# A change to a kernel

A Trainium2 kernel in Tile. Each change is traced through the code before it is run; then its result is given, and at the end why.

## The inputs

From the reference program:

~~~python
kernel_name = 'mk_gnn_preln_d1_gnn_r8_ca77dd'
_drawn_inputs = setup_inputs
def setup_inputs(seed: int=0):
    np.random.seed(seed)
    _w = jnp.asarray
    def _rec_inputs():
        import jax
        import jax.numpy as jnp
        _gk = jax.random.key(seed)
        x = -0.000202 + 1 * jax.random.normal(jax.random.fold_in(_gk, 1), (6250, 128), jnp.float32)
        src = jax.random.randint(jax.random.fold_in(_gk, 2), (200000,), 0, 6250, jnp.int32)
        dst = jnp.minimum((6250 * jax.random.uniform(jax.random.fold_in(_gk, 3), (200000,)) ** 2.0).astype(jnp.int32), 49999)
        _o = jnp.argsort(dst, stable=True)
        src = src[_o]
        dst = dst[_o]
        edge_attr_20 = jax.random.uniform(jax.random.fold_in(_gk, 11), (200000, 20), jnp.float32, 0.0, 1)
        edge_weight1 = jax.random.uniform(jax.random.fold_in(_gk, 13), (200000, 1), jnp.float32, 0.0, 1)
        return (x, src, dst, edge_attr_20, edge_weight1)
    x, src, dst, edge_attr_20, edge_weight1 = _rec_inputs()
    def _L0_gnn_setup():
        import jax, jax.numpy as jnp
        import numpy as np
        N_ATOMS = 6250
        N_PAIRS = 200000
        F = 128
        NF = 128
        RBF = 20
        LOG2 = float(np.log(2.0))
        def shifted_softplus(x):
            return jax.nn.softplus(x) - LOG2
        key = jax.random.key(seed)
        ks = jax.random.split(key, 12)
        inv = lambda n: 1.0 / np.sqrt(n)
        return {'atomic_embedding': jax.random.normal(ks[0], (N_ATOMS, F), jnp.float32), 'pair_indices': jax.random.randint(ks[1], (2, N_PAIRS), 0, N_ATOMS, jnp.int32), 'f_ij': jax.random.uniform(ks[2], (N_PAIRS, RBF), jnp.float32), 'f_ij_cutoff': jax.random.uniform(ks[3], (N_PAIRS, 1), jnp.float32), 'W_in': jax.random.normal(ks[4], (F, NF), jnp.float32) * inv(F), 'W_f1': jax.random.normal(ks[5], (RBF, NF), jnp.float32) * inv(RBF), 'b_f1': jnp.zeros((NF,), jnp.float32), 'W_f2': jax.random.normal(ks[6], (NF, NF), jnp.float32) * inv(NF), 'b_f2': jnp.zeros((NF,), jnp.float32), 'W_o1': jax.random.normal(ks[7], (NF, F), jnp.float32) * inv(NF), 'b_o1': jnp.zeros((F,), jnp.float32), 'W_o2': jax.random.normal(ks[8], (F, F), jnp.float32) * inv(F), 'b_o2': jnp.zeros((F,), jnp.float32)}
    _L0_gnn_all = _L0_gnn_setup()
    _L0_gnn_in = {k: v for k, v in _L0_gnn_all.items() if k in ('W_in', 'W_f1', 'b_f1', 'W_f2', 'b_f2', 'W_o1', 'b_o1', 'W_o2', 'b_o2')}
    del _L0_gnn_all
    return {'x': x, 'src': src, 'dst': dst, 'edge_attr_20': edge_attr_20, 'edge_weight1': edge_weight1, 'L0_gnn_W_in': _L0_gnn_in['W_in'], 'L0_gnn_W_f1': _L0_gnn_in['W_f1'], 'L0_gnn_b_f1': _L0_gnn_in['b_f1'], 'L0_gnn_W_f2': _L0_gnn_in['W_f2'], 'L0_gnn_b_f2': _L0_gnn_in['b_f2'], 'L0_gnn_W_o1': _L0_gnn_in['W_o1'], 'L0_gnn_b_o1': _L0_gnn_in['b_o1'], 'L0_gnn_W_o2': _L0_gnn_in['W_o2'], 'L0_gnn_b_o2': _L0_gnn_in['b_o2']}
def setup_inputs(seed=0):
    import zlib
    import numpy as np
    out = dict(_drawn_inputs(seed))
    spreads = {'L0_gnn_b_f1': (0.0, 0.1),
     'L0_gnn_b_f2': (0.0, 0.1),
     'L0_gnn_b_o1': (0.0, 0.1),
     'L0_gnn_b_o2': (0.0, 0.1)}
    factors = {}
    for name, (base, spread) in spreads.items():
        noise = np.random.default_rng([zlib.crc32(name.encode()), seed]).standard_normal(out[name].shape)
        drawn = base * np.exp(spread * noise) if base else spread * noise
        out[name] = jnp.asarray(drawn.astype(out[name].dtype))
    for name, factor in factors.items():
        out[name] = (out[name] * factor).astype(out[name].dtype)
    return out
~~~

## The kernel

This version passes the check below. Parts that the changes do not touch are left out, as marked.

~~~python
from contextlib import ExitStack
import concourse.bass as bass
import concourse.tile as tile
from concourse import mybir
from concourse._compat import with_exitstack
F32 = mybir.dt.float32
BF16 = mybir.dt.bfloat16
I32 = mybir.dt.int32
I16 = mybir.dt.int16
F16 = mybir.dt.float16
AF = mybir.ActivationFunctionType
ALU = mybir.AluOpType
AX = mybir.AxisListType
PSUM = bass.MemoryType.PSUM
DRAM = bass.MemoryType.DRAM
SP = mybir.EngineType.SP
EPS = 1e-5
P = 128
SC = 1024
# ... lines 20 to 28 stand in the diff
RND = 8
# ... lines 30 to 41 stand in the diff
    "l_scan": (1, "D1"), "l_before": (1, "PE2"), "l_index": (1, "D0"), "l_id": (2, "DR"), "l_place": (4, "PE2"),
    "l_take": (1, "D0"), "l_dg": (0, "AE"), "l_same": (1, "D0"), "l_sum": (1, "PE2"), "l_copy": (1, "L"),
    "l_ji": (1, "DM"), "l_int": (4, "L"),
# ... lines 45 to 48 left out
BIG = 1024
# ... lines 50 to 54 left out
LCAP = 7
LZERO = (9, 11, 13, 41)
PW = 387
MW = 388
# ... lines 59 to 62 left out
HB = 64
NR = 3 * WIN
NACC = 4
# ... lines 66 to 70 left out
def tile_gnn(ctx: ExitStack, tc: tile.TileContext, x, fB, cT, srcT, srcr, srci, dstr, win_, wf1, wf2, bias, bo1c, wo1,
# ... lines 72 to 74 left out
    NP = x.shape[0]
    NB, RB, BE = fB.shape
    EP = NB * BE
    KF = 6 * RB
    K1 = KF + 3
    FE = RB * BE // P
    NSC = EP // SC
    HALF = NSC // 2
    spread = big(NSC)
    NCH = -(-n_edges // P)
    NQ = -(-NCH // 4)
# ... lines 86 to 91 left out
    GN = NP // GRP
# ... lines 93 to 95 left out
    Z2, Z3 = [0, 1, 1, 2, 2, 3, 3, 3, 3, 3], range(14, 44, 3)
    mpq = sorted_quads(NQ)
    mpi = {q: n for n, q in enumerate(mpq)}
# ... lines 99 to 106 stand in the diff
    SR = -(-NS // 2)
    LB, LE = listed(NS) if spread else (0, 0)
    CE = min(128, EP // P) if spread else EP // P
    CB = min(4 * NS + 64, EP // P) if spread else 0
    lend = splain[LE - 1] if LE else 0
    scat = [0] * (NQ + 60)
    for q in splain:
        scat[q + (2 if LB <= plain[q] < LE else 4)] += min(4, NCH - 4 * q)
    NW = -(-(LE - LB) // SW)
    LR = P * NW
    ZL = ACC_R // ZR // P
    wsize = [min(SW, LE - LB - SW * w) for w in range(NW)]
    wend = [splain[LB + SW * w + wsize[w] - 1] for w in range(NW)]
# ... lines 120 to 127 stand in the diff
    dp = ctx.enter_context(tc.tile_pool(name="dp", bufs=1, space=DRAM))
    pg = ctx.enter_context(tc.tile_pool(name="pg", bufs=2))
    edge = ctx.enter_context(ExitStack())
    ld = edge.enter_context(tc.tile_pool(name="ld", bufs=3))
    wk = edge.enter_context(tc.tile_pool(name="wk", bufs=2))
    sp_ = edge.enter_context(tc.tile_pool(name="sp", bufs=4))
    ps = edge.enter_context(tc.tile_pool(name="ps", bufs=2, space=PSUM))
    accs = []
    for k in range(NACC):
# ... lines 137 to 166 left out
    unit2 = cp.tile([P, 2, P], BF16, name="unit2")
    trib = cp.tile([P, P], BF16, name="trib")
# ... lines 169 to 171 left out
    dropT = cp.tile([P, EP // P], BF16, name="dropT")
    exts = []
# ... lines 174 to 176 left out
    mos = []
# ... lines 178 to 207 left out
    def xt_load(g):
        o, T = groups[g]
        t_ = ld.tile([P, 2, P], F32, tag="xt", name="xt", bufs=2)
# ... lines 211 to 242 left out
    def prep_tp(g):
        T = groups[g][1]
        hps = ps.tile([P, 4, P], F32, tag="B", name="hps", bufs=4)
# ... lines 246 to 253 left out
    def prep_mm(g):
        T = groups[g][1]
        xps = ps.tile([P, 4, P], F32, tag="B", name="xps", bufs=4)
# ... lines 257 to 272 left out
    def prep_x3(g):
# ... lines 274 to 276 left out
        nc.vector.tensor_tensor(x3[:, :T, 2], pst[g]["rm"][:, :T], x3[:, :T, 1], op=ALU.subtract)
        tab_write(g)
    def tab_write(g):
        o, T = groups[g]
        nc.sync.dma_start(tab[o * 3:(o + T * P) * 3, :].rearrange("(p t k) f -> p t k f", t=T, k=3),
# ... lines 282 to 292 stand in the diff
        nc.vector.tensor_reduce(fmax[:, b:b + 1], fst[b]["f"], axis=AX.X, op=ALU.max, apply_absolute_value=True)
    def fb_2(b):
        fr = wk.tile([P, FE], F32, tag="fr", name="fr", bufs=1)
        nc.vector.tensor_tensor(fr, fst[b]["f"], fst[b]["f3"][:, 0], op=ALU.subtract)
        fst[b]["fr"] = fr
    def fb_3(b):
        nc.scalar.copy(fst[b]["f3"][:, 1], fst[b]["fr"])
    def fb_4(b):
        f3 = fst[b]["f3"]
# ... lines 302 to 345 left out
    def s1_oh(q):
        if q % 2 == 0:
            rb = loads[q // 2][1]
            oh = wk.tile([P, 512], BF16, tag="oh", name="oh")
# ... lines 350 to 354 left out
    def sb_load(k):
        n = min(2, NS - 2 * k) * SEG
        t_ = ld.tile([P, 2 * SEG], I16, tag="sb", name="sb", bufs=4)
        nc.sync.dma_start(t_[:, :n], src16[k:k + 1, :n].to_broadcast([P, n]))
        sbs[k] = t_
    def plainq(q):
        return q not in mpi and not LB <= plain[q] < LE
    def s1_eq(q):
# ... lines 363 to 369 stand in the diff
                                    v[:, 2 * b * P:2 * (b + 1) * P].rearrange("p (i t) -> p t i", t=2),
                                    srcT_sb[:, n * 4 + 2 * b:n * 4 + 2 * b + 2].unsqueeze(2).to_broadcast([P, 2, P]),
                                    op=ALU.is_equal)
        st[q]["eq"] = eq
# ... lines 374 to 376 left out
    def l_eq(k):
        n = 2 * k
        eq = wk.tile([P, 4, P, 2], BF16, tag="eql", name="eql", bufs=2)
# ... lines 380 to 383 left out
    def l_count(g):
        t = ps.tile([P, 512], F32, tag="B", name="lcnt", bufs=4)
        for k in range(2):
            eq = lst.pop(("eq", 2 * g + k))
# ... lines 388 to 407 left out
        t = ps.tile([P, 512], F32, tag="B", name="lpre", bufs=4)
        nc.tensor.matmul(t[:, 0:1], tri, lst.pop(("tot", w)), start=True, stop=True)
        lst["pre", w] = t
    def l_index(w):
# ... lines 412 to 416 left out
        oh = sp_.tile([P, P + LCAP + 1], BF16, tag="loh", name="loh", bufs=1)
        nc.vector.tensor_scalar(oh[:, :P + LCAP], iotl, pre, None, op0=ALU.is_equal)
        bad = sp_.tile([P, 4 * SW], F32, tag="lbad", name="lbad", bufs=1)[:, :n]
        nc.vector.tensor_scalar(bad, row, float(P), None, op0=ALU.is_gt)
        nc.vector.scalar_tensor_tensor(bad, j, float(LCAP), bad, op0=ALU.is_gt, op1=ALU.max)
# ... lines 422 to 429 left out
    def l_id(w):
        n0 = 4 * (LB + SW * w)
        jd = lst.pop(("jd", w))
        own = sp_.tile([P, LCAP], F32, tag="lown", name="lown", bufs=1)
# ... lines 434 to 440 left out
        nc.vector.tensor_tensor(two[:, :, 1], own, two[:, :, 0], op=ALU.subtract)
        lst["two", w] = two
    def l_place(w):
        t = ps.tile([P, 512], F32, tag="B", name="lid", bufs=4)
        oh, two = lst.pop(("oh", w)), lst.pop(("two", w))
        for k in range(LCAP):
            o = LCAP - 1 - k
            nc.tensor.matmul(t[:, 0:2], oh[:, o:o + P], two[:, k], start=(k == 0), stop=(k == LCAP - 1))
        lst["lid", w] = t
# ... lines 450 to 456 stand in the diff
            nc.sync.dma_start(t_[:, k], accs[k][o:o + P, :])
    def l_start(j):
        mp["L", j] = {"so": idl[:, j:j + 1]}
    def l_dg(j):
        dg = wk.tile([P, P], F32, tag="ldg", name="ldg", bufs=1)
        nc.scalar.mul(dg, idt, idl[:, j:j + 1])
        mp["L", j]["dg"] = dg
    def l_same(j):
        eq = wk.tile([P, P], F32, tag="leq", name="leq", bufs=1)
        nc.vector.tensor_scalar(eq, mp["L", j].pop("row")[:, :P], idl[:, j:j + 1], None, op0=ALU.is_equal)
        mp["L", j]["eq"] = eq
    def l_sum(j):
        t = ps.tile([P, 512], F32, tag="B", name="lsum", bufs=4)
        for k in range(NACC):
            nc.tensor.matmul(t[:, :P], mp["L", j]["eq"], lst["m", j][:, k], start=(k == 0), stop=(k == NACC - 1))
        nc.tensor.matmul(t[:, P:P + 1], mp["L", j]["eq"], wgt, start=True, stop=True)
# ... lines 473 to 480 left out
        nc.vector.scalar_tensor_tensor(jd[:, 1:2], mp["L", j]["os"][:, P:P + 1], wgt2, jd[:, 0:1], op0=ALU.is_lt,
                                       op1=ALU.mult)
# ... lines 483 to 494 left out
            nc.tensor.matmul(xg[:, c, :], st[q]["oh"][a:a + NR, c * P:(c + 1) * P], wn[a:a + NR, c * P // seg_of(q // 2), :],
                             start=True, stop=True)
# ... lines 497 to 522 left out
            pp = ps.tile([P, 2, 256], F32, tag="B", name="pp", bufs=4)
            for c in range(2):
                k = 2 * h + c
                nc.tensor.matmul(pp[:, c, :129], st[q]["eq"][:, k, :], m[:, k, :129], start=True, stop=True)
# ... lines 527 to 566 left out
    def scatter(s, ji, rows=ACC_R):
        k = acc_of(sc_n[0])
        sc_n[0] += 1
        nc.gpsimd.indirect_dma_start(out=accs[k][:rows, :], out_offset=bass.IndirectOffsetOnAxis(ap=ji, axis=0), in_=s,
# ... lines 571 to 576 stand in the diff
        srcf = wk.tile([P, 4 * RKQ], F32, tag="srcf", name="srcf", bufs=1)
        o = 4 * (NS + RKQ * r)
        nc.vector.tensor_scalar(srcf[:, :nc4], srcT_sb[:, o:o + nc4], float(GN // 2), None, op0=ALU.subtract)
        srcf = srcf[:, :nc4]
        cnt = wk.tile([P, 4 * RKQ], F32, tag="cnt", name="cnt", bufs=1)[:, :nc4]
        nc.vector.tensor_scalar(cnt, srcf, 1.0 / GN, 0.5 / GN, op0=ALU.mult, op1=ALU.add)
        nc.vector.tensor_scalar(cnt, cnt, MAGIC, MAGIC, op0=ALU.add, op1=ALU.subtract)
        n = [P, nc4, GRP]
        G = wk.tile([P, 4 * RKQ, GRP], BF16, tag="G", name="G", bufs=1)
# ... lines 586 to 598 stand in the diff
        parts = []
        a = n // (m * w) * m * w
        if a:
            parts.append((0, a, m))
        if a < n:
            parts.append((a, n, (n - a) // w))
        for a, b, c in parts:
            o = ps_t[:, a:b].rearrange("p (j c) -> p j c", c=c * w)
            v = src[:, a:b].rearrange("p (j c) -> p j c", c=c * w)
            for k in range(1, c):
                nc.tensor.matmul(o[:, :, k * w:], onesb, v[:, :, :(c - k) * w], start=False,
                                 stop=(b == n and k == c - 1))
# ... lines 611 to 647 stand in the diff
        for c in range(4):
            nc.vector.tensor_scalar(pm[:, c], iotp, rk[r]["pos"][:, 4 * j + c:4 * j + c + 1], None,
                                    op0=ALU.is_equal)
        mp.setdefault(q, {})["pm"] = pm
    def high(t):
        return t.bitcast(BF16)[:, :, 1::2]
    def part_new(q):
        mp.setdefault(q, {})["pt"] = pg.tile([P, 4, MW], F32, tag="pt", name="pt")
        return mp[q]["pt"]
    def part_rem(q, k):
        pt = mp[q]["pt"]
        a = pt[:, :, (k - 1) * P:k * P]
        nc.vector.tensor_tensor(pt[:, :, k * P:(k + 1) * P], a, high(a), op=ALU.subtract)
        if k == 2:
            del st[q]
    def part_ext(q):
# ... lines 664 to 701 stand in the diff
        nc.scalar.activation(jd[:, 0:1], mp[q]["so"], AF.Identity, bias=off)
        mp[q]["jd"] = jd
# ... lines 704 to 712 stand in the diff
        mp[q]["row"] = t
    def over_eq(q):
        eq = wk.tile([P, P], BF16, tag="oeq", name="oeq", bufs=1)
        nc.vector.tensor_scalar(eq, mp[q].pop("row")[:, :P], mp[q]["so"], None, op0=ALU.is_equal)
# ... lines 717 to 723 stand in the diff
        mp[q]["sum"] = t
    def over_copy(q):
        s = sp_.tile([P, 132], F32, tag="os", name="os", bufs=6)
        nc.scalar.copy(s[:, :P + 4], mp[q].pop("sum")[:, :P + 4])
        mp[q]["os"] = s
    def over_ji(q):
        s, jd = mp[q]["os"], mp[q]["jd"]
        nc.vector.scalar_tensor_tensor(jd[:, 1:2], s[:, P + 3:P + 4], wgt2, jd[:, 0:1], op0=ALU.is_lt, op1=ALU.mult)
    def over_int(q):
        ji = sp_.tile([P, 1], I32, tag="oji", name="oji", bufs=5)
        nc.scalar.activation(ji, mp[q]["jd"][:, 1:2], AF.Identity, bias=trash)
# ... lines 735 to 764 stand in the diff
            else:
                nc.vector.tensor_tensor(v, t[:, :GN], v, op=ALU.add)
    def s3_scatter(q):
        if q in mpi:
# ... lines 769 to 779 left out
    def load_idx(s, lo, hi, tag, **kw):
        dst_sb = pg.tile([HALF, hi - lo], I32, tag=tag, name="dst_sb", **kw)
        nc.sync.dma_start(dst_sb, dstr[s * HALF:(s + 1) * HALF, lo:hi])
        idx[s, lo] = dst_sb
    def c_load(b):
        n = min(4 * CQ, EP // P - 4 * CQ * b)
# ... lines 786 to 793 stand in the diff
        eng.tensor_copy(srcT_sb[:, a:b], late["srci", a])
    def src_rows(tag, cast_tag):
        src_i = pg.tile([SR, SC], I32, tag=tag, name="src_i")
        nc.sync.dma_start(src_i, srci[:SR, :])
# ... lines 798 to 804 stand in the diff
        nc.scalar.preload_act_table_set("natural_log_exp_and_others")
        nc.gpsimd.memset(zero, 0.0)
        nc.gpsimd.iota(iotw, pattern=[[1, GN // 2 + SLOTS]], base=-(GN // 2), channel_multiplier=0, allow_small_or_imprecise_dtypes=True)
        fts = []
        for i in range(2):
            ft_ = cp.tile([P, 2 * SC], BF16, name=f"ft{i}")
# ... lines 811 to 814 left out
        xt_load(0)
        nc.scalar.dma_start(con, consts)
# ... lines 817 to 827 stand in the diff
        for b in (0, HB):
            nc.sync.dma_start(bf[b:b + 3], bias[0:1, :].to_broadcast([3, P]))
        c_load(0)
        base_i = cp.tile([HALF, 2, SC // WSEG], I32, name="base_i")
        base_3 = cp.tile([HALF, 2, SC // WSEG], I32, name="base_3")
        ext = cp.tile([HALF, 6], F32, name="ext")
# ... lines 834 to 836 left out
        def split3(dst, src, rows, c0, tag):
# ... lines 838 to 842 left out
            nc.vector.tensor_tensor(p[:, 2], r, p[:, 1], op=ALU.subtract)
            nc.vector.tensor_scalar(dst, p[:, 0], con[:rows, c0:c0 + 1], None, op0=ALU.mult)
            for k in range(1, 3):
                nc.vector.scalar_tensor_tensor(dst, p[:, k], con[:rows, c0 + k:c0 + k + 1], dst, op0=ALU.mult,
                                               op1=ALU.add)
        def rel(s, lo, hi, tag, pool=wk, **kw):
            dst_sb = idx[s, lo]
            we = seg_of(s * HALF)
            k0, k1 = lo // we, hi // we
# ... lines 852 to 858 stand in the diff
            rel_b = pool.tile([HALF, hi - lo], BF16, tag=tag, name="rel_b", **kw)
            nc.vector.tensor_scalar(rel_b, rel_f, 255.0, None, op0=ALU.min)
            nc.sync.dma_start(reld[s * HALF:(s + 1) * HALF, lo:hi], rel_b)
            return rel_f
        def rel_ext(k, rel_f):
            nc.vector.tensor_reduce(ext[:, k:k + 1], rel_f, axis=AX.X, op=ALU.max)
            nc.vector.tensor_reduce(ext[:, 3 + k:4 + k], rel_f, axis=AX.X, op=ALU.min)
# ... lines 866 to 891 left out
        ms = []
# ... lines 893 to 924 left out
        def at(i, point, fn, *a):
            hooks.setdefault((i, point), []).append((fn, a))
        def put(name, base, fn, *a, busy=()):
            d, point = AT[name]
            i = max(clear(base + d, busy) if busy else base + d, 0)
            at(i, point, fn, *a)
            return i
        def run(i, point):
            for fn, a in hooks.pop((i, point), []):
                fn(*a)
# ... lines 935 to 941 stand in the diff
            at(CQ * b - CQ // 2, "L", c_load, b)
        def half_load(k):
            t_ = pg.tile([HALF, SEG], I32, tag="pm", name="half")
            nc.sync.dma_start(t_, dstr[HALF:2 * HALF, k * SEG:(k + 1) * SEG])
            idx[1, k * SEG] = t_
        def half_piece(k):
            lo, hi = k * SEG, (k + 1) * SEG
            rel_ext(1 + k, rel(1, lo, hi, "x3", bufs=1))
# ... lines 950 to 997 left out
        def late_bias():
# ... lines 999 to 1001 left out
            bps = ps.tile([P, 4, P], F32, tag="B", name="bps", bufs=4)
# ... lines 1003 to 1006 left out
        def bound_abs():
            t_ = wk.tile([K1, P], F32, tag="h", name="wabs", bufs=1)
# ... lines 1009 to 1012 left out
        def bound_sum():
            t_ = ps.tile([P, 512], F32, tag="B", name="gps", bufs=4)
# ... lines 1015 to 1018 left out
        def large_own():
            nc.vector.tensor_reduce(zcol[:, 1:2], fmax, axis=AX.X, op=ALU.max)
            nc.vector.scalar_tensor_tensor(zcol[:, 1:2], zcol[:, 1:2], 1.0, zcol[:, 0:1], op0=ALU.max, op1=ALU.mult)
            nc.vector.tensor_scalar(zcol[:, 2:3], zcol[:, 1:2], ZMAX, None, op0=ALU.is_gt)
        def large_any():
            t_ = ps.tile([P, 512], F32, tag="B", name="lps", bufs=4)
            nc.tensor.matmul(t_[:, 0:1], onesf, zcol[:, 2:3], start=True, stop=True)
            late["lps"] = t_
        def large_all():
# ... lines 1028 to 1034 stand in the diff
            T = tgroups[g][1]
            tp = ps.tile([P, 4, P], F32, tag="B", name="rtp", bufs=4)
            for t in range(T):
                nc.tensor.transpose(tp[:, t, :], pst["r", g][:, t, :], idt)
            pst["p", g] = tp
        def r0_add(g):
            o, T = tgroups[g]
            v = nodes(accT, o, T)
            nc.vector.tensor_tensor(v, tiles(pst["p", g], T), v, op=ALU.add)
        def x_load(k):
            tag, n = (("pt", 3), ("pt", 3), ("pm", 2), ("pm", 2))[k]
            t_ = pg.tile([P, MW, 4] if tag == "pt" else [P, 4, 2 * P], F32, tag=tag, name="xl")
# ... lines 1047 to 1076 left out
        at(mid + 7 if spread else 0, "D0", late_add)
        xl = {}
        for k in range(4):
            at(mpq[-1] + 7 + k, "L", x_load, k)
        for g in range(10, len(tgroups)):
            at(max(NQ + 1, mpq[-1] + 11), "L", x_last, g)
        for g in range(len(tgroups)):
            at(mpq[-1] + (10 if g < 10 else 7) + g, "D2", x_bias, g)
        r0_at = 0
# ... lines 1086 to 1092 stand in the diff
            i = mpq[RKQ * r]
# ... lines 1094 to 1103 stand in the diff
            assert k <= i + 1
            at(k, AT["rk_slot"][1], rank_slot, r)
        for k in range(1, -(-NS // 2)):
            if not LB <= 2 * k < LE:
                at(max(0, splain[2 * k] - 4), "L", sb_load, k)
        for w in range(NW):
# ... lines 1110 to 1137 left out
            k = put("l_int", k, over_int, ("L", w))
            at(k, "S", over_scatter, ("L", w))
        if LE:
            for k in range(NACC):
                at(LZERO[k], "L", zero_list, k)
        for q in mpq:
            put("pm", q, perm_oh, q)
            put("rem1", q, part_rem, q, 1)
# ... lines 1146 to 1167 stand in the diff
                put("over_eq", k, over_eq, q)
                k = put("over_sum", q, over_sum, q, busy=units)
# ... lines 1170 to 1173 left out
        last = mpq[-1]
        for r, us in enumerate(uslots):
            for s, k in enumerate(us):
                for h in range(3):
                    d, point = AT[f"so{h}"]
# ... lines 1179 to 1185 stand in the diff
        first = min(2, NQ) if spread else 0
        for q in range(first):
# ... lines 1188 to 1264 left out
    nc.vector.tensor_reduce(dmax, dropT, axis=AX.X, op=ALU.max)
# ... lines 1266 to 1279 left out
    with tc.For_i(0, redo, 1):
# ... lines 1281 to 1288 left out
        with tc.For_i(0, trips, 1) as ci:
# ... lines 1290 to 1306 left out
            ft = wk.tile([P, P], BF16, tag="oh", name="fft")
# ... lines 1308 to 1313 left out
            x3 = wk.tile([P, 3, P], BF16, tag="pt", name="fx3")
# ... lines 1315 to 1333 left out
            nc.vector.scalar_tensor_tensor(a, z, 0.0, e, op0=ALU.max, op1=ALU.add)
            W = ps.tile([P, P], F32, tag="A", name="fW", bufs=4)
            nc.tensor.matmul(W, onesb[HB:], b2rep[HB:, 0, :], start=True, stop=False)
            nc.tensor.matmul(W, a, w2, start=False, stop=True)
# ... lines 1338 to 1344 stand in the diff
            s = wk.tile([P, P], F32, bufs=1, tag="dg", name="fs")
            nc.scalar.copy(s, pp[:, :P])
            dlt = wk.tile([P, 2], F32, bufs=1, tag="dlt", name="dlt")
            nc.vector.tensor_scalar(dlt[:, 0:1], scol, trash, None, op0=ALU.subtract)
            nc.vector.scalar_tensor_tensor(dlt[:, 1:2], pp[:, 128:129], wgt2, dlt[:, 0:1], op0=ALU.is_lt, op1=ALU.mult)
            ji = wk.tile([P, 1], I32, bufs=1, tag="fji", name="fji")
            nc.vector.tensor_scalar(ji, dlt[:, 1:2], trash, None, op0=ALU.add)
            nc.gpsimd.indirect_dma_start(out=accs[1][:, :], out_offset=bass.IndirectOffsetOnAxis(ap=ji[:, 0:1], axis=0),
                                         in_=s, in_offset=None, compute_op=ALU.add)
    edge.close()
    la = ctx.enter_context(tc.tile_pool(name="la", bufs=TAIL_AHEAD + 2))
    tk = ctx.enter_context(tc.tile_pool(name="tk", bufs=3))
    pt = ctx.enter_context(tc.tile_pool(name="pt", bufs=2, space=PSUM))
    with tc.manual_schedule():
        tl = {}
        TG = len(tgroups)
        def t_load(g, k):
            o, T = tgroups[g]
            t_ = la.tile([P, 4, P], F32, tag=f"a{k}", name="ta_in")
# ... lines 1364 to 1450 left out
def sorted_quads(nq):
    qs, q = [], MP0
# ... lines 1453 to 1460 left out
def unit_slots(rounds):
# ... lines 1462 to 1464 left out
    for r, qs in enumerate(rounds):
# ... lines 1466 to 1468 left out
        us = []
# ... lines 1470 to 1481 left out
def clear(i, busy, n=1):
    while any(i + k in busy for k in range(n)):
        i += 1
    return i
# ... lines 1486 to 1505 left out
def _layout(inputs):
# ... lines 1507 to 1538 left out
    cols = np.array([4 * q + c for q in order for c in range(4)])
# ... lines 1540 to 1569 left out
def kernel(**inputs):
    import numpy as np
# ... lines 1572 to 1578 stand in the diff
        arrays[f"in_{name}_dram"] = a
        args.append(nc.dram_tensor(f"in_{name}_dram", a.shape, mybir.dt.from_np(a.dtype), kind="ExternalInput").ap())
# ... lines 1581 to 1585 left out
~~~

## The check

Each version is built for the chip and then run in the instruction-level simulator with its race detector on. The run must end, and the outputs must be finite and agree with the reference within bounds. A version can fail by a data race, a semaphore race, a deadlock, NaN or inf, wrong values, a read of memory that it has not written, or a refusal by the build. The simulator fills memory that was never written with NaN and refuses most reads of bytes that still belong to an earlier tile. Tile gives a tile its slot at its first write; tiles of one tag take their slots in the order in which the code first writes them, while other ready work may be reordered; a deadlock over slots is found when the kernel is built.

## Change 1, to the kernel above

~~~diff
--- before.py
+++ after.py
@@ -20,9 +20,13 @@
 SEG = 512
 GRP = 16
 CAP = 32
-BCAP = 16
-OVC = 128
-SLOTS = GRP * BCAP + OVC
+BCAP = 8
+XCAP = 6
+DENSE = 32
+SLOTS = 2 * P
+BLK = 4
+TS = 5
+SGB = 2
 MP0 = 8
 MPGAPS = (2,)
 MPEND = 1
@@ -30,12 +34,12 @@
 RKQ = 8
 ULAG = 7
 AT = {
-    "pm": (1, "D2"), "rem1": (2, "DM"), "rem2": (2, "DR"), "ext": (2, "AX"), "p0": (3, "PE2"), "p1": (3, "PE2"),
-    "p2": (4, "PE1"), "p3": (4, "PE1"), "o0": (4, "A0"), "o1": (4, "A0"), "o2": (5, "L"), "o3": (5, "A0"), "rg0": (4, "A1"), "rg1": (5, "A1"),
-    "over_pe": (1, "PE1"), "over_out": (1, "PE1"), "over_idx": (5, "DM"), "over_dg": (6, "L"), "over_row": (6, "PE2"),
+    "pm": (1, "D2"), "rem1": (2, "DM"), "rem2": (2, "DR"), "ext": (2, "AX"),
+    "over_idx": (6, "DM"), "over_dg": (7, "L"), "over_row": (6, "PE2"),
     "over_eq": (1, "D0"), "over_sum": (8, "PE2"), "over_copy": (1, "A0"), "over_ji": (2, "DM"), "over_int": (3, "AX"),
-    "so0": (-4, "D2"), "so1": (-2, "D2"), "so2": (-1, "DR"), "evac": (1, "DM"), "unit": (0, "PE2"), "rk_group": (-6, "DR"),
-    "rk_local": (-2, "D2"), "rk_count": (-5, "PE2"), "rk_own": (-4, "D0"), "rk_over": (-2, "PE2"), "rk_slot": (-1, "D1"),
+    "so0": (-4, "D2"), "so1": (-2, "D2"), "so2": (-1, "DR"), "evac": (1, "DM"), "unit": (0, "PE2"), "rk_group": (-8, "DR"),
+    "rk_count": (-7, "PE2"), "rk_own": (-6, "D0"), "rk_again": (-5, "PE2"), "rk_rest": (-4, "D0"), "rk_over": (-3, "PE2"),
+    "rk_slot": (-2, "D1"),
     "stat": (-1, "DR"), "rs0": (0, "AX"), "norm": (0, "D2"), "tp": (1, "PE2"), "relu": (2, "AE"), "mm": (2, "PE1"),
     "x1": (3, "L"), "rm": (3, "D0"), "x2": (3, "A2"), "x3": (4, "DR"), "fmax": (-4, "D2"), "f1": (0, "A1"),
     "f2": (0, "D2"), "f3": (1, "A2"), "f4": (1, "D2"), "l_eq": (1, "DM"), "l_count": (2, "PE2"), "l_dup": (1, "D0"),
@@ -99,8 +103,10 @@
     rounds = unit_rounds(mpq)
     uslots = unit_slots(rounds)
     units = {i for us in uslots for i in us}
-    mbufs = [max(len(qs) + sum(q > qs[-1] and q + 4 <= us[2 * j + 1] for q in mpq) for qs, us in zip(rounds, uslots))
-             for j in range(2)]
+    blocks = [mpq[b:b + BLK] for b in range(0, len(mpq), BLK)]
+    rblocks = [range(r * RND // BLK, -(-(r * RND + len(qs)) // BLK)) for r, qs in enumerate(rounds)]
+    mbufs = [max(len(bs) + sum(qs[0] + 4 <= us[s] for qs in blocks[bs[-1] + 1:]) for bs, us in zip(rblocks, uslots))
+             for s in range(4)]
     splain = [q for q in range(NQ) if q not in mpi]
     plain = {q: n for n, q in enumerate(splain)}
     NS = len(splain)
@@ -120,8 +126,8 @@
     wlag = [LLAG] * (NW - 1) + [LASTLAG]
     for w in range(NW):
         scat[wend[w] + wlag[w] + 4] += 1
-    for q in mpq[1::2] + mpq[-1:] * (len(mpq) % 2):
-        scat[q + 10] += 1
+    for qs in blocks:
+        scat[qs[-1] + 13] += 1
     RET = max(120, sum(scat) - 64)
     ret_at = min(i for i in range(len(scat)) if sum(scat[:i + 1]) >= RET)
     cp = ctx.enter_context(tc.tile_pool(name="cp", bufs=1))
@@ -282,11 +288,11 @@
                           pst[g]["x3"][:, :T])
         del pst[g]
     def fb_load(b):
-        t_ = ld.tile([P, FE], F32, tag="fb", name="fb", bufs=2)
+        t_ = ld.tile([P, FE], F32, tag="fb", name="fb", bufs=1)
         nc.sync.dma_start(t_, fB[b].rearrange("r e -> (r e)").rearrange("(p e) -> p e", p=P))
         fst[b] = {"f": t_}
     def fb_1(b):
-        f3 = wk.tile([P, 3, FE], BF16, tag="f3", name="f3", bufs=2)
+        f3 = wk.tile([P, 3, FE], BF16, tag="f3", name="f3", bufs=1)
         nc.scalar.copy(f3[:, 0], fst[b]["f"])
         fst[b]["f3"] = f3
     def fb_max(b):
@@ -363,7 +369,7 @@
         if not plainq(q):
             return
         n = plain[q]
-        eq = wk.tile([P, 4, P], F32, tag="eq", name="eq", bufs=3)
+        eq = wk.tile([P, 4, P], F32, tag="eq", name="eq", bufs=SGB)
         v = sbs[n // 2][:, n % 2 * SEG:(n % 2 + 1) * SEG]
         for b in range(2):
             nc.vector.tensor_tensor(eq[:, 2 * b:2 * b + 2],
@@ -450,7 +456,7 @@
     def l_take(w):
         nc.vector.tensor_reduce(idl[:, w:w + 1], lst.pop(("lid", w))[:, 0:2], axis=AX.X, op=ALU.add)
     def l_load(j):
-        t_ = wk.tile([P, NACC, P], F32, tag="lm", name="lm", bufs=2)
+        t_ = wk.tile([P, NACC, P], F32, tag="lm", name="lm", bufs=1)
         lst["m", j] = t_
         for k in range(NACC):
             o = l_base(j)
@@ -571,6 +577,7 @@
                                      in_offset=None, compute_op=ALU.add)
     rk = {}
     mp = {}
+    blk = {}
     def rank_group(r):
         qs = mpq[RKQ * r:RKQ * r + RKQ]
         nc4 = 4 * len(qs)
@@ -586,13 +593,6 @@
         nc.vector.tensor_tensor(G[:, :nc4], iot[:, :GRP].unsqueeze(1).to_broadcast(n),
                                 cnt.unsqueeze(2).to_broadcast(n), op=ALU.is_equal)
         rk[r] = {"G": G[:, :nc4], "n": nc4, "qs": qs, "srcf": srcf, "cnt": cnt}
-    def rank_local(r):
-        nc4 = rk[r]["n"]
-        ext = exts[r % 2]
-        nc.vector.scalar_tensor_tensor(ext[:, :nc4, 1], rk[r]["cnt"], float(-GN), rk[r]["srcf"], op0=ALU.mult,
-                                       op1=ALU.add)
-        nc.scalar.copy(ext[:, :nc4, 2], rk[r]["cnt"])
-        rk[r]["ext"] = ext
     def before_me(ps_t, src, w, m, own=False):
         n = src.shape[1]
         nc.tensor.matmul(ps_t, trib if own else tri, src, start=True, stop=False)
@@ -611,37 +611,61 @@
     def rank_count(r):
         n = rk[r]["n"]
         t = ps.tile([P, 512], F32, tag="B", name="rkp", bufs=4)
-        before_me(t[:, :n * GRP], rk[r]["G"].rearrange("p x g -> p (x g)"), GRP, 2, own=True)
+        nc.tensor.matmul(t[:, :n * GRP], trib, rk[r]["G"].rearrange("p x g -> p (x g)"), start=True, stop=True)
         rk[r]["ps"] = t
+    def own_rank(r, tag):
+        n = rk[r]["n"]
+        rank = wk.tile([P, 4 * RKQ], F32, tag=tag, name=tag, bufs=1)[:, :n]
+        nc.vector.tensor_reduce(rank, rk[r]["ps"][:, :n * GRP].rearrange("p (x g) -> p x g", g=GRP), axis=AX.X,
+                                op=ALU.max)
+        return rank
     def rank_own(r):
         n = rk[r]["n"]
-        rank = wk.tile([P, 4 * RKQ], F32, tag="rank", name="rank", bufs=1)[:, :n]
-        nc.vector.tensor_reduce(rank, rk[r]["ps"][:, :n * GRP].rearrange("p (x g) -> p x g", g=GRP), axis=AX.X,
-                                op=ALU.max)
+        rank = own_rank(r, "rank")
         ov = wk.tile([P, 4 * RKQ], BF16, tag="ov", name="ov", bufs=1)[:, :n]
         nc.vector.tensor_scalar(ov, rank, float(BIG + BCAP), None, op0=ALU.is_ge)
+        nc.vector.tensor_tensor(rk[r]["G"], rk[r]["G"], ov.unsqueeze(2).to_broadcast([P, n, GRP]), op=ALU.mult)
         rk[r]["rank"], rk[r]["ov"] = rank, ov
+    def rank_again(r):
+        n = rk[r]["n"]
+        t = ps.tile([P, 512], F32, tag="B", name="rkq", bufs=4)
+        before_me(t[:, :n * GRP], rk[r]["G"].rearrange("p x g -> p (x g)"), GRP, 4, own=True)
+        rk[r]["ps"] = t
+    def rank_rest(r):
+        n = rk[r]["n"]
+        rank = own_rank(r, "rank2")
+        ov = wk.tile([P, 4 * RKQ], BF16, tag="ov2", name="ov2", bufs=1)[:, :n]
+        nc.vector.tensor_scalar(ov, rank, float(BIG + XCAP), None, op0=ALU.is_ge)
+        rk[r]["rank2"], rk[r]["ov2"] = rank, ov
     def rank_over(r):
         t = ps.tile([P, 512], F32, tag="B", name="rko", bufs=4)
-        before_me(t[:, :rk[r]["n"]], rk[r]["ov"], 1, 8)
+        before_me(t[:, :rk[r]["n"]], rk[r]["ov2"], 1, 4)
         rk[r]["po"] = t
     def rank_slot(r):
-        n = rk[r]["n"]
-        po = rk[r]["po"][:, :n]
-        ov = rk[r]["ov"]
-        a = wk.tile([P, 4 * RKQ], F32, tag="ra", name="ra", bufs=1)[:, :n]
-        nc.vector.scalar_tensor_tensor(a, rk[r]["cnt"], float(BCAP), rk[r]["rank"], op0=ALU.mult, op1=ALU.add)
+        d = rk[r]
+        n = d["n"]
+        cnt, rank, rank2, ov, ov2, po = d["cnt"], d["rank"], d["rank2"], d["ov"], d["ov2"], d["po"][:, :n]
+        ext = exts[r % 2]
+        srcf = d["srcf"]
+        nc.vector.scalar_tensor_tensor(srcf, cnt, float(-GN), srcf, op0=ALU.mult, op1=ALU.add)
+        nc.vector.scalar_tensor_tensor(rank2, rank2, float(P), rank, op0=ALU.add, op1=ALU.subtract)
         t = wk.tile([P, 4 * RKQ], F32, tag="rt", name="rt", bufs=1)
         tn = t[:, :n]
-        nc.vector.scalar_tensor_tensor(tn, po, float(BIG + GRP * BCAP), a, op0=ALU.add, op1=ALU.subtract)
-        nc.vector.tensor_tensor(tn, tn, ov, op=ALU.mult)
-        nc.vector.tensor_tensor(a, a, tn, op=ALU.add)
-        nc.vector.scalar_tensor_tensor(tn, po, float(OVC), ov, op0=ALU.is_ge, op1=ALU.mult)
+        nc.vector.tensor_scalar(tn, po, float(GRP), 1.0 - 8.0 * GRP, op0=ALU.is_ge, op1=ALU.mult)
+        nc.vector.scalar_tensor_tensor(rank, cnt, float(BCAP), rank, op0=ALU.mult, op1=ALU.add)
+        nc.vector.tensor_tensor(rank2, rank2, ov, op=ALU.mult)
+        nc.vector.scalar_tensor_tensor(tn, po, 8.0, tn, op0=ALU.mult, op1=ALU.add)
+        nc.vector.tensor_tensor(rank, rank, rank2, op=ALU.add)
+        nc.vector.tensor_tensor(ext[:, :n, 0], srcf, ov2, op=ALU.mult)
+        nc.vector.scalar_tensor_tensor(tn, tn, float(BIG + P + XCAP), rank, op0=ALU.add, op1=ALU.subtract)
+        nc.vector.scalar_tensor_tensor(ext[:, :n, 1], ov2, 4096.0, srcf, op0=ALU.mult, op1=ALU.add)
+        nc.vector.tensor_tensor(tn, tn, ov2, op=ALU.mult)
+        nc.scalar.copy(ext[:, :n, 2], cnt)
+        o = 4 * (NS + RKQ * r)
+        nc.vector.scalar_tensor_tensor(dropT[:, o:o + n], po, float(DENSE), ov2, op0=ALU.is_ge, op1=ALU.mult)
         pos = wk.tile([P, 4 * RKQ], F32, tag="pos", name="pos")
-        nc.vector.scalar_tensor_tensor(pos[:, :n], tn, 4096.0, a, op0=ALU.mult, op1=ALU.add)
-        o = 4 * (NS + RKQ * r)
-        nc.vector.tensor_copy(dropT[:, o:o + n], tn)
-        rk[r] = {"pos": pos, "ext": rk[r]["ext"]}
+        nc.vector.tensor_tensor(pos[:, :n], rank, tn, op=ALU.add)
+        rk[r] = {"pos": pos, "ext": ext}
     def perm_oh(q):
         r, j = divmod(mpi[q], RKQ)
         pm = pg.tile([P, 4, SLOTS], BF16, tag="pm", name="pm")
@@ -664,38 +688,39 @@
         r, j = divmod(mpi[q], RKQ)
         nc.scalar.copy(mp[q]["pt"][:, :, 3 * P:MW], rk[r]["ext"][:, 4 * j:4 * j + 4])
     def permute(q, k):
-        h, s = divmod(k, 2)
         t = ps.tile([P, 512], F32, tag="B", name="pq", bufs=4)
-        for c in (2 * h, 2 * h + 1):
-            nc.tensor.matmul(t[:, :MW], mp[q]["pm"][:, c, s * P:(s + 1) * P], high(mp[q]["pt"][:, c:c + 1, :MW])[:, 0],
-                             start=(c == 2 * h), stop=(c == 2 * h + 1))
+        cs = range(4) if k == 4 else (k,)
+        for c in cs:
+            nc.tensor.matmul(t[:, :MW], mp[q]["pm"][:, c, (k == 4) * P:(k == 4) * P + P],
+                             high(mp[q]["pt"][:, c:c + 1, :MW])[:, 0], start=(c == cs[0]), stop=(c == cs[-1]))
         mp[q]["q", k] = t
     def perm_out(q, k):
-        h, s = divmod(k, 2)
-        if s == 0:
-            mp[q]["sg", h] = wk.tile([P, 2, MW], BF16, tag="eq", name="sg", bufs=3)
-        nc.scalar.copy(mp[q]["sg", h][:, s], mp[q].pop(("q", k))[:, :MW])
-    def regroup(q, h):
-        sg = mp[q].pop(("sg", h))
-        for j in range(2):
-            if h == 0:
-                mp[q]["ms", j] = wk.tile([P, 2, MW], BF16, tag=f"ms{j}", name="mst", bufs=mbufs[j])
-            nc.sync.dma_start(mp[q]["ms", j][h::2].rearrange("p s f -> p (s f)"),
-                              sg[j * HB:(j + 1) * HB].rearrange("p s f -> p (s f)"))
-    def over_pe(q):
-        qs = mpq[mpi[q] // 2 * 2:mpi[q] + 1]
-        t = ps.tile([P, 512], F32, tag="B", name="po", bufs=4)
-        for p in qs:
-            for c in range(4):
-                nc.tensor.matmul(t[:, :PW], mp[p]["pm"][:, c, GRP * BCAP:], high(mp[p]["pt"][:, c:c + 1, :PW])[:, 0],
-                                 start=(p == qs[0] and c == 0), stop=(p == q and c == 3))
-        mp[q]["po"] = t
-    def over_out(q):
-        nc.scalar.copy(mos[mpi[q] // 2 % 2][:, :PW], mp[q].pop("po")[:, :PW])
+        if k == 4:
+            mp[q]["sg"] = wk.tile([P, TS, MW], BF16, tag="eq", name="sg", bufs=SGB)
+        nc.scalar.copy(mp[q]["sg"][:, k], mp[q].pop(("q", k))[:, :MW])
+    def mo_of(q):
+        return mos[mpi[q] // BLK % 2]
+    def regroup(q):
+        sg = mp[q].pop("sg")
+        b, t = divmod(mpi[q], BLK)
+        mo = mo_of(q)
+        if t == 0:
+            for s in range(4):
+                m = wk.tile([P, TS, MW], BF16, tag=f"ms{s}", name="mst", bufs=mbufs[s])
+                if len(blocks[b]) < BLK:
+                    nc.vector.memset(m, 0.0)
+                blk[b, s] = m
+            if len(blocks[b]) < BLK:
+                nc.vector.memset(mo[:, :PW], 0.0)
+        for s in range(4):
+            nc.sync.dma_start(blk[b, s][t::BLK].rearrange("p c f -> p (c f)"),
+                              sg[s * CAP:(s + 1) * CAP].rearrange("p c f -> p (c f)"))
+        for e in range(2):
+            nc.sync.dma_start(mo[DENSE * t + GRP * e:DENSE * t + GRP * (e + 1), :PW], sg[XCAP + e::BCAP, 4, :PW])
     def over_idx(q):
-        mo = mos[mpi[q] // 2 % 2]
+        mo = mo_of(q)
         so = sp_.tile([P, 1], F32, tag="ovs", name="ovs", bufs=5)
-        nc.vector.scalar_tensor_tensor(so, mo[:, PW - 1:PW], float(GN), mo[:, PW - 2:PW - 1], op0=ALU.mult, op1=ALU.add)
+        nc.vector.scalar_tensor_tensor(so, mo[:, PW - 1:PW], float(GN), mo[:, 3 * P:3 * P + 1], op0=ALU.mult, op1=ALU.add)
         mp[q]["so"] = so
     def over_dg(q):
         jd = sp_.tile([P, 2], F32, tag="ojd", name="ojd", bufs=5)
@@ -704,9 +729,9 @@
     def over_row(q):
         t = ps.tile([P, 512], F32, tag="B", name="orow", bufs=4)
         if q in mpi:
-            mo = mos[mpi[q] // 2 % 2]
+            mo = mo_of(q)
             for k in range(2):
-                nc.tensor.matmul(t[:, :P], mo[:, PW - 2 + k:PW - 1 + k].to_broadcast([P, P]), unit2[:, k],
+                nc.tensor.matmul(t[:, :P], mo[:, 3 * P + 2 * k:3 * P + 2 * k + 1].to_broadcast([P, P]), unit2[:, k],
                                  start=(k == 0), stop=(k == 1))
         else:
             nc.tensor.matmul(t[:, :P], onesf, mp[q]["dg"], start=True, stop=True)
@@ -717,7 +742,7 @@
         mp[q]["eq"] = eq
     def over_sum(q):
         t = ps.tile([P, 512], F32, tag="B", name="osum", bufs=4)
-        mo = mos[mpi[q] // 2 % 2]
+        mo = mo_of(q)
         nc.tensor.matmul(t[:, :P + 4], mp[q]["eq"], mo[:, 2 * P:], start=True, stop=False)
         nc.tensor.matmul(t[:, :P], mp[q]["eq"], mo[:, P:2 * P], start=False, stop=False)
         nc.tensor.matmul(t[:, :P], mp[q]["eq"], mo[:, :P], start=False, stop=True)
@@ -735,30 +760,33 @@
         mp[q]["ji"] = ji
     def over_scatter(q):
         scatter(mp[q]["os"][:, :P], mp[q]["ji"][:, 0:1])
+    def cols_of(r):
+        return [(b, c) for b in rblocks[r] for c in range(TS)]
     def unit_oh(r, s, h):
-        qs = rounds[r]
-        for q in qs[h * len(qs) // 3:(h + 1) * len(qs) // 3]:
-            so = wk.tile([P, GN], BF16, tag="so", name="so", bufs=RND + 1)
-            w = mp[q]["ms", s // 2][:, s % 2].bitcast(F32)
+        cols = cols_of(r)
+        for b, c in cols[h * len(cols) // 3:(h + 1) * len(cols) // 3]:
+            so = wk.tile([P, GN], BF16, tag="so", name="so", bufs=RND // BLK * TS + 1)
+            w = blk[b, s][:, c].bitcast(F32)
             nc.vector.tensor_scalar(so, iotw[:, :GN], w[:, 3 * P // 2:3 * P // 2 + 1], None, op0=ALU.is_equal)
-            mp[q]["oh"] = so
+            ohs[b, c] = so
     un = {}
+    ohs = {}
     def unit_pe(r, s):
         ts = []
         for g in range(4):
             t = ps.tile([P, 512], F32, tag="B", name="un", bufs=4)
             ts.append(t)
-        qs = rounds[r]
-        for q in qs:
+        cols = cols_of(r)
+        for b, c in cols:
             for k in range(3):
                 for g in range(4):
                     v = slice(g * CAP, (g + 1) * CAP)
-                    nc.tensor.matmul(ts[g][:, :GN], mp[q]["ms", s // 2][v, s % 2, k * P:(k + 1) * P], mp[q]["oh"][v],
-                                     start=(q == qs[0] and k == 0), stop=(q == qs[-1] and k == 2))
+                    nc.tensor.matmul(ts[g][:, :GN], blk[b, s][v, c, k * P:(k + 1) * P], ohs[b, c][v],
+                                     start=((b, c) == cols[0] and k == 0), stop=((b, c) == cols[-1] and k == 2))
         un[r, s] = ts
     def unit_evac(r, s):
         for g, t in enumerate(un.pop((r, s))):
-            o = (8 * (s % 2) + 4 * (s // 2) + g) * GN
+            o = (4 * s + g) * GN
             v = accT[:, o:o + GN]
             if r == 0:
                 nc.vector.tensor_copy(v, t[:, :GN])
@@ -786,8 +814,8 @@
         t_ = ld.tile([P, 4 * CQ], F32, tag="cb", name="cb", bufs=2)
         nc.sync.dma_start(t_[:, :n], cT[:, 4 * CQ * b:4 * CQ * b + n])
         late["c", b] = t_
-    def src_cols(a, b):
-        t_ = wk.tile([P, b - a], I32, tag="lm", name="srci", bufs=2)
+    def src_cols(a, b, tag="lm", bufs=1):
+        t_ = wk.tile([P, b - a], I32, tag=tag, name="srci", bufs=bufs)
         nc.sync.dma_start(t_, srcT[:, a:b])
         late["srci", a] = t_
     def src_narrow(a, b, eng):
@@ -798,7 +826,7 @@
         late["src_i"] = src_i, cast_tag
     def src_cast(eng):
         src_i, tag = late.pop("src_i")
-        s16 = pg.tile([SR, SC], I16, tag=tag, name="s16")
+        s16 = wk.tile([SR, SC], I16, tag=tag, name="s16", bufs=2)
         eng.tensor_copy(s16, src_i)
         nc.sync.dma_start(src16[:SR, :], s16)
     with tc.manual_schedule():
@@ -817,11 +845,11 @@
         fb_load(0)
         nc.scalar.dma_start(idt, ident)
         load_idx(0, 0, SC, "pm")
-        src_rows("pm", "pt")
+        src_rows("pm", "eql")
         nc.scalar.dma_start(win_sb, win_)
         nc.scalar.dma_start(w1f, wf1)
         for a, b in ((0, CE), (4 * NS, CB)) if CB > CE else ((0, CE),):
-            src_cols(a, b)
+            src_cols(a, b, "e", 3)
             src_narrow(a, b, nc.gpsimd)
         nc.sync.dma_start(w2, wf2)
         nc.vector.memset(bf, 0.0)
@@ -852,7 +880,8 @@
             b_ = base_i[:, s, k0:k1]
             nc.vector.tensor_scalar(b_, dst_sb[:, ::we], con[:HALF, 5 + s:6 + s], 0.0, op0=ALU.min, op1=ALU.max)
             nc.vector.tensor_scalar(base_3[:, s, k0:k1], b_, 3.0, None, op0=ALU.mult)
-            rel_f = wk.tile([HALF, hi - lo], F32, tag="f3", name="rel_f", bufs=2)
+            rel_f = (pg.tile([HALF, hi - lo], F32, tag="pt", name="rel_f") if hi - lo > SEG else
+                     wk.tile([HALF, hi - lo], F32, tag="eql", name="rel_f", bufs=2))
             nc.vector.tensor_tensor(
                 rel_f.rearrange("p (h e) -> p h e", e=we), dst_sb.rearrange("p (h e) -> p h e", e=we),
                 b_.unsqueeze(2).to_broadcast([HALF, k1 - k0, we]), op=ALU.subtract)
@@ -935,7 +964,7 @@
         at(2 if spread else 0, "D2", rel_ext, 0, rel0)
         if CE < EP // P:
             w = (CE + 4 * NS) // 2
-            for i, a, b in ((8, CE, w), (10, w, 4 * NS), (13, CB, EP // P)):
+            for i, a, b in ((8, CE, w), (14, w, 4 * NS), (20, CB, EP // P)):
                 at(i, "L", src_cols, a, b)
                 at(i + 4, "D2", src_narrow, a, b, nc.vector)
         for b in range(1, -(-NQ // CQ)):
@@ -1028,7 +1057,7 @@
             nc.vector.tensor_scalar(zcol[:, 3:4], late["lps"][:, 0:1], 0.0, None, op0=ALU.is_gt)
         def r0_load(g):
             o, T = tgroups[g]
-            t_ = ld.tile([P, 4, P], F32, tag="fb", name="r0t", bufs=2)
+            t_ = ms[g % 2].rearrange("p a b -> p (a b)")[:, :4 * P].rearrange("p (t f) -> p t f", f=P)
             nc.sync.dma_start(wide(t_[:, :T], T), rows(accs[0], o, T))
             pst["r", g] = t_
         def r0_tp(g):
@@ -1086,7 +1115,7 @@
         for g in range(len(tgroups)):
             i = clear(max(r0_at + 1, ret_at + 5), units)
             r0_at = i
-            at(i - 2, "L", r0_load, g)
+            at(i - 1, "L", r0_load, g)
             at(i, "PE2", r0_tp, g)
             at(i + 1, "D0", r0_add, g)
         for r in range(-(-len(mpq) // RKQ)):
@@ -1094,10 +1123,13 @@
             early = i < 8
             i = max(i, 6)
             put("rk_group", i, rank_group, r)
-            put("rk_local", i, rank_local, r)
             k = put("rk_count", i, rank_count, r, busy=units)
             k = max(k + 1, i + AT["rk_own"][0])
             at(k, AT["rk_own"][1], rank_own, r)
+            k = clear(max(k, i + AT["rk_again"][0]), units)
+            at(k, AT["rk_again"][1], rank_again, r)
+            k = max(k + 1, i + AT["rk_rest"][0])
+            at(k, AT["rk_rest"][1], rank_rest, r)
             k = clear(max(k, i + AT["rk_over"][0]), units)
             at(k, AT["rk_over"][1], rank_over, r)
             k = max(k + 1, i + AT["rk_slot"][0])
@@ -1146,22 +1178,26 @@
             put("rem2", q, part_rem, q, 2)
             put("ext", q, part_ext, q)
             if q + 4 in units:
-                for s in range(4):
-                    at(q + 3, "PE2", permute, q, s)
-                for s in range(4):
-                    at(q + 3, "PE2", perm_out, q, s)
-                for h in range(2):
-                    at(q + 4, "L", regroup, q, h)
+                at(q + 3, "PE1", permute, q, 4)
+                at(q + 3, "PE1", permute, q, 0)
+                at(q + 3, "PE2", perm_out, q, 4)
+                at(q + 3, "PE2", perm_out, q, 0)
+                for k in range(1, 4):
+                    at(q + 3, "PE2", permute, q, k)
+                for k in range(1, 4):
+                    at(q + 3, "PE2", perm_out, q, k)
+                at(q + 4, "L", regroup, q)
             else:
-                for s in range(4):
-                    put(f"p{s}", q, permute, q, s)
-                    put(f"o{s}", q, perm_out, q, s)
-                for h in range(2):
-                    put(f"rg{h}", q, regroup, q, h)
-            if mpi[q] % 2 or q == mpq[-1]:
-                k = mpq[mpi[q] + 1] if mpi[q] + 1 < len(mpq) else q + 2
-                put("over_pe", k, over_pe, q)
-                put("over_out", k, over_out, q)
+                at(q + 3, "PE1", permute, q, 4)
+                for k in range(2):
+                    at(q + 3, "PE2", permute, q, k)
+                for k in (4, 0, 1):
+                    at(q + 4, "A0", perm_out, q, k)
+                for k in range(2, 4):
+                    at(q + 4, "PE1", permute, q, k)
+                    at(q + 4, "A2", perm_out, q, k)
+                at(q + 5, "L", regroup, q)
+            if q == blocks[mpi[q] // BLK][-1]:
                 put("over_idx", q, over_idx, q)
                 put("over_dg", q, over_dg, q)
                 k = put("over_row", q, over_row, q, busy=units)
@@ -1179,7 +1215,7 @@
                     at(max(k + d, us[s - 1] if s else uslots[r - 1][3] if r else 0), point, unit_oh, r, s, h)
                 put("unit", k, unit_pe, r, s)
                 put("evac", k, unit_evac, r, s)
-        banked = (prep_tp, prep_mm, rank_count, rank_over, permute, over_pe, over_row, over_sum, late_bias, r0_tp,
+        banked = (prep_tp, prep_mm, rank_count, rank_again, rank_over, permute, over_row, over_sum, late_bias, r0_tp,
                   l_count, l_sum, l_before, l_place)
         full = {-1: False}
         r0_end = r0_at
@@ -1338,7 +1374,7 @@
             m = wk.tile([P, 132], F32, tag="xc", name="fm")
             nc.vector.tensor_copy(m[:, 128:129], wgt)
             nc.vector.scalar_tensor_tensor(m[:, :P], W, ok[:, 3:4], xw, op0=ALU.mult, op1=ALU.mult)
-            eq = wk.tile([P, P], F32, tag="eq", name="feq", bufs=3)
+            eq = wk.tile([P, P], F32, tag="eq", name="feq", bufs=SGB)
             nc.vector.tensor_tensor(eq, sb, scol.to_broadcast([P, P]), op=ALU.is_equal)
             pp = ps.tile([P, 132], F32, tag="B", name="fpp", bufs=4)
             nc.tensor.matmul(pp[:, :129], eq, m[:, :129], start=True, stop=True)
@@ -1572,7 +1608,7 @@
     import concourse.bacc as bacc
     from concourse.bass_utils import run_bass_kernel_spmd
     n_nodes, n_edges = inputs["x"].shape[0], inputs["src"].shape[0]
-    nc = bacc.Bacc("TRN2", target_bir_lowering=False, num_devices=1, dynamic_dma_scratch_size=8192)
+    nc = bacc.Bacc("TRN2", target_bir_lowering=False, num_devices=1, dynamic_dma_scratch_size=4096)
     arrays, args = {}, []
     for name, a in _layout(inputs).items():
         a = np.ascontiguousarray(a)
~~~

### Trace

1. Inventory, in diff order.
- Constants: BCAP 8, XCAP 6, DENSE 32, SLOTS 256, BLK 4, TS 5, SGB 2; AT entries are retimed.
- `blocks`, `rblocks`, `mbufs` now cover four `ms{s}` tags; `scat` gets one scatter per block.
- Tags `fb`, `f3`, `lm` drop to one buffer; `eq` drops to two.
- `rank_local` is removed; `rank_again` and `rank_rest` are added; `rank_slot` is rewritten and fills `ext` columns 0, 1, 2.
- `permute`/`perm_out` yield five columns; `regroup` fills `blk[b, s]` and `mo`; `over_pe` is removed.
- `unit_oh`, `unit_pe`, `unit_evac` work over (block, column).
- Prologue: `src_cols`, `s16`, `rel_f` change tags. `r0_load` uses `ms[g % 2]`. DMA scratch becomes 4096.

2. Main slots. `rank_count` multiplies only by `trib`, so rank is BIG plus the rank inside one chunk of 128 edges. `ov` marks rank >= 8. Slot is cnt*8+rank, 0..127. `permute` with k in 0..3 takes `pm[:, k, 0:128]`, one chunk to one column, so chunks do not collide. That agrees.

3. Extra slots. `rank_own` multiplies `G` by `ov` after the first count is read; `rank_again` uses `before_me(..., GRP, 4)`: n*16 = 512, blocks of 64 columns, so predecessors are the quad's four chunks. An edge not in `ov` has no BIG diagonal and its counts stay at most 512, so `ov2` (>= 1030) is zero there. In `rank_slot`, `rank2 = rank2+128-rank`, times `ov`, added to cnt*8+rank, gives 128+8*cnt+r2 with r2 < 6. Positions 6 and 7 of each eight remain free.

4. Do dense slots collide? tn = 8*po + (po>=16)*(-127) + BIG+134. po=0 gives 134 (position 6), po=15 gives 254, po=16 gives 135, po=31 gives 255, po=32 gives 263, outside 256, and `dropT` is set by `po >= 32`. All 32 are distinct. Each of these DVE operations has at most one PSUM input (`po`).

5. Could a dense edge also be counted by the unit? `ext` 1 is 4096*ov2+srcf, the high half of the float32 that `unit_oh` compares; it lies near 4096, far outside `iotw`. For other edges `ext` 0 is 0, so the float is exactly srcf. An empty slot compares as 0 but its features are 0. `over_idx` reads 3P (srcf*ov2) and PW-1 (cnt); `over_row` reads 3P and 3P+2, the same pair. Integers up to about 196 are exact in bf16.

6. Regroup. `blk[b, s][t::BLK]` is 32 partitions at t+4i; source `sg[32s:32s+32]` has 32. i = 8g+slot lands at 32g+4*slot+t, inside group g's row tile. `unit_pe` takes `v` = 32g..32g+31 and a separate bank per g; `unit_evac` offset (4s+g)*GN matches group 4s+g. `mo` rows 32t+16e take `sg[6+e::8, 4]`, 16 rows; four quads fill 128. A short last block is zeroed in the four tiles and in `mo[:, :PW]`; column 387 is not overwritten. The partition steps are in dim 0, which the DMA page of the Trainium skill requires.

7. Is a block read before its last quad arrives? With two blocks, `cols` has 10 entries: h=0 takes 0..2, h=1 takes 3..5, and entry 5 is in block 1. If a unit sits at last q + 7, h=1 runs at q+5, D2, while `regroup` is at q+5, L. The point order is in left-out lines; the old table put `o2` at (5,"L") before `o3` (5,"A0") and `rg1` (5,"A1"), and `c_load` hooks sit at L, which fits L coming first. No fault follows from the printed lines.

8. `mbufs`: two blocks per full round plus blocks with `qs[0] + 4 <= us[s]`. The earliest regroup is q+4, so every tile first written before that unit is counted. `rblocks` assumes that each round before the last has exactly RND quads; `unit_rounds` is left out. `so` has 11 buffers for 10 entries, the same one spare as 9 for 8.

9. `mo` reuse: block b+2 starts at least five sorted quads after b's end. With a step of at least two that is q+10, regrouped at q+14 or later, after `over_sum` near q+8. The `pos` pair: `perm_oh` of a round ends before the second next `rank_slot`. `pm`: written q+1, last read q+4, two buffers, next-next write q+5. That closes.

10. Rank inputs. r=0 has i=8, so `rank_group` lands at 0 and needs 32 columns; CB = 4NS+64 covers r=0 and r=1. Round 2 starts at mpq[16] >= 40, its group at 32 or later; the last `src_cols` is narrowed at 24. The `lm` uses 8/12, 14/18, 20/24 never overlap.

11. Tags. `rel_f` of SC is 4096 B in `pt` (6208 B); of SEG it is 2048 B in `eql` (2048 B). `s16` is 2048 B in `eql`. `sg` is 3880 B. The SBUF total cannot be formed, since many tiles are left out; `sg`/`ms` grow while `fb`, `f3`, `lm`, `pm` and the scratch shrink.

12. Single buffers and `eq` with two. `sg` lives from q+4 A0 to q+5 L, or q+3 PE2 to q+4 L; plain `eq` shares the slots. Whether a third lifetime overlaps depends on the left-out main loop, as do `fb_load` and `l_load` times. A slot deadlock remains possible but is not shown. PSUM tag B holds three `pq` banks from q+3 to q+4, and `rank_again` is added to `banked`, which records it for bank checks.

13. `r0_load` writes 512 floats flat into `ms[g % 2]`. Load at i-1 and transpose at i alternate tiles, so its own reuse is sound. The lines making and using `ms` are left out; if plain quads still use a preset column there, values would be wrong. Nothing printed shows this.

14. Weighing. Slot arithmetic, regroup mapping, one-hot encoding and overflow path agree. The riskiest access is `unit_oh` on the second block; `at(q + 5, "L", regroup, q)` closes it if L leads the iteration. Residual risks are slot deadlock, space, and `ms` reuse. The forecast is a pass.

Verdict before the run: it passes the check (chance of passing: 66 in 100).

### Result

The version passed the check. It also gave the right result on a Trainium2 chip.

## Why change 1 passed

A near version read memory that it had not written, or went out of bounds:

~~~text
RuntimeError: Attempt to read data for sbuf tensor mst_40258 (id: 4498) accessed memory that's potentially conflicting with
  - mst_37851 (line 709, id: 4268)
~~~

From that version to this one:

~~~diff
--- before.py
+++ after.py
@@ -709,5 +709,5 @@
                 m = wk.tile([P, TS, MW], BF16, tag=f"ms{s}", name="mst", bufs=mbufs[s])
                 if len(blocks[b]) < BLK:
-                    nc.vector.memset(m.bitcast(F32)[:, :, 3 * P // 2:3 * P // 2 + 1], 4096.0)
+                    nc.vector.memset(m, 0.0)
                 blk[b, s] = m
             if len(blocks[b]) < BLK:
~~~

A block tile `blk[b, s]` is filled by four quads, each through `[t::BLK]`, which covers 32 of its 128 partitions. When `len(blocks[b]) < BLK`, some partitions never receive a quad. `unit_pe` still reads every row group in full: `blk[b, s][v, c, k * P:(k + 1) * P]` with `v` of 32 partitions and k from 0 to 2, so all 384 feature columns.

`nc.vector.memset(m, 0.0)` keeps this right. It writes all 128 × 5 × 388 elements before the regroup DMAs. In a missing slot the index is 0, which can match a node in `iotw`, but the features are 0 and add nothing.

The near version wrote only float column `3 * P // 2`, that is bf16 columns 384 and 385, with 4096.0. That made the one-hot row zero, but left the features holding the slot's earlier tile. Its message names `mst_40258` against `mst_37851`, both from the tile call of `m`. The reader is likely the `unit_pe` matmul, since the column that `unit_oh` reads was written. The deciding rule is the checker's, seen in the message: most reads of bytes still belonging to an earlier tile are refused, a matmul operand's even where its factor is zero. What the near version would give on a chip was not run.

The trace in hindsight. Step 6 holds the deciding fact, "A short last block is zeroed in the four tiles", but does not follow it to the full-height reads in `unit_pe`. Step 14 ranked the second block's `unit_oh` as riskiest instead.

Step 11 is false in listing `pm` among tags that "shrink". The `perm_oh` tile falls from 4 × 384 × 2 = 3072 to 2048 bytes. The tag's slot stays 4096, set by `load_idx(0, 0, SC, "pm")` and by the `[P, 4, 2 * P]` F32 tile of `x_load`.

Steps 7, 8, 12 and 13 rested partly on left-out lines. The pass settles the doubts about space, slot deadlock, hook order and reuse of `ms` for this input.

To carry over. When several producers are packed into one tile by strided partitions, check the last, partly filled tile: every element a full-height matmul reads must be written, because a marker that makes the other operand zero does not make the read legal for the checker.
